# A change to a kernel

A Trainium2 kernel in raw Bass. Each change is traced through the code before it is run; then its result is given, and at the end why.

## The inputs

From the reference program:

~~~python
kernel_name = 'mk_adj_preln_d4_adj_r2_2c6823'
~~~

The reference program's inputs, by name, type and shape:

~~~text
x: float32 [4096, 256]
adj: float32 [4096, 4096]
L0_gnn_weightr: float32 [256, 256]
L0_gnn_weightd: float32 [256, 256]
L0_gnn_bias: float32 [256]
L1_gnn_W: float32 [256, 256]
L1_gnn_b: float32 [256]
L2_gnn_W: float32 [256, 256]
L2_gnn_b: float32 [256]
L3_gnn_W: float32 [256, 256]
L3_gnn_b: float32 [256]
~~~

## The kernel

This version passes the check below.

~~~python
import concourse.bass as bass
from concourse import mybir
from contextlib import ExitStack
P = 128
N = 4096
C = 256
T = N // P
KT = C // P
CHUNK = 512
CT = CHUNK // P
NCH = N // CHUNK
STREAMED = 3
STAGES = 3
BURST = 7
LENGTHS = (8, 10, 12, 14, 14, 14, 20, 21, 28, 28)
H_BOUND = C ** 0.5
G_SCALE = 2.0 ** 15 / H_BOUND
H_SCALE = 2.0 ** 10
LN_EPS = 1e-5
LEAK = 0.01
F32 = mybir.dt.float32
F16 = mybir.dt.float16
F8 = mybir.dt.float8e4
I32 = mybir.dt.int32
ALU = mybir.AluOpType
ACT = mybir.ActivationFunctionType
AX = mybir.AxisListType
def plan_partials():
    halves = [(ch, 0) for ch in range(STREAMED, NCH)] + [(ch, 1) for ch in reversed(range(STREAMED, NCH))]
    units = [(ch, c, n) for (ch, c), n in zip(halves[-len(LENGTHS):], LENGTHS)]
    bursts, u, at = [], 0, 0
    for j in range(T):
        there = 2 * (j // 2) + 2
        steps = []
        while len(steps) < BURST and u < len(units) and at < min(units[u][2], there):
            steps.append((u, at))
            at += 1
        if u < len(units) and at == units[u][2]:
            u, at = u + 1, 0
        bursts.append(steps)
    assert u == len(units)
    return units, bursts
def build(nc, x_in, adj, wr, wd, b0, w1t, b1, w2t, b2, w3, b3, out):
    ctx = ExitStack()
    with ctx:
        def sb(name, shape, dt):
            return ctx.enter_context(nc.sbuf_tensor(name, shape, dt))
        def sem(name):
            return ctx.enter_context(nc.semaphore(name))
        x_dram = nc.dram_tensor("x_between_layers", (N, C), F32, kind="Internal").ap()
        g_dram = nc.dram_tensor("g_next", (NCH, P, CT * 2 * C), F16, kind="Internal").ap()
        units, bursts = plan_partials()
        first_left = {(ch, c): n for ch, c, n in units}
        partial_dram = nc.dram_tensor("partial_sums", (len(units), P, CHUNK), F32, kind="Internal").ap()
        a8 = sb("a8", [P, T, N], F8)
        g = sb("g", [P, T, 2, C], F16)
        arena = sb("arena", [P, 4 * (N // 2)], F32)
        stage = arena[:, 0:STAGES * (N // 2)].rearrange("p (s n) -> p s n", s=STAGES)
        def part(first, words):
            return arena[:, first:first + words]
        CW = CT * C
        pooledT = part(0, 2 * CW).rearrange("p (b k n) -> p b k n", b=2, k=KT)
        pooled_parts = part(0, 2 * CW).bitcast(F16).rearrange("p (b s k n) -> p b s k n", b=2, s=2, k=KT)
        x = part(2 * CW, 2 * CW).rearrange("p (b t c) -> p b t c", b=2, t=CT)
        update = part(4 * CW, CW).rearrange("p (t c) -> p t c", t=CT)
        gfull = part(5 * CW, CW).rearrange("p (t c) -> p t c", t=CT)
        g_out = part(6 * CW, CW).bitcast(F16).rearrange("p (t s c) -> p t s c", t=CT, s=2)
        w_raw = part(4 * CW, 3 * KT * C).rearrange("p (l k n) -> p l k n", l=3, k=KT)
        partial_out = part(6 * CW, CW).rearrange("p (b n) -> p b n", b=2)
        partial_in = part(7 * CW, CW).rearrange("p (k n) -> p k n", k=KT)
        w_in_raw = part(7 * CW, 2 * KT * C).rearrange("p (w k n) -> p w k n", w=2, k=KT)
        diag = part(7 * CW, CW // 2).bitcast(F16).rearrange("p (b t n) -> p b t n", b=2, t=CT)
        odd_diag = part(7 * CW + CW // 2, CT * P).rearrange("p (t n) -> p t n", t=CT)
        slots = sb("slots", [P, 6, KT, C], F32)
        y0 = slots[:, 0]
        x_pairs = slots[:, 1:3]
        w_in = slots[:, 3:5].rearrange("p w k n -> p (w k n)").bitcast(F16) \
            .rearrange("p (w s k n) -> p w s k n", w=2, s=2, k=KT)
        hT = slots[:, 5].rearrange("p a c -> p (a c)").bitcast(F16) \
            .rearrange("p (s k b n) -> p s k b n", s=2, k=KT, b=2)
        w_proj = slots[:, 0:4].rearrange("p l k n -> p (l k n)").bitcast(F16) \
            .rearrange("p (l s k n) -> p l s k n", l=4, s=2, k=KT)
        bias = slots[:, 4:6].rearrange("p s a c -> p (s a) c")
        ident = sb("ident", [P, P], F32)
        rowsum = sb("rowsum", [P, T, 2], F32)
        deg1 = sb("deg1", [P, T], F32)
        deg = sb("deg", [P, T], F32)
        deg_bits = sb("deg_bits", [P, T], I32)
        deg_odd = sb("deg_odd", [P, T], F32)
        deg_even = sb("deg_even", [P, T], F32)
        dinv1 = sb("dinv1", [P, T], F32)
        dinv = sb("dinv", [P, T], F32)
        out_scale = sb("out_scale", [P, 4, T], F32)
        g_scale = sb("g_scale", [P, 4, T], F32)
        wmax_part = sb("wmax_part", [P, 1], F32)
        wmax = sb("wmax", [P, 2], F32)
        maxes_part = sb("maxes_part", [P, 4], F32)
        maxes = sb("maxes", [P, 4], F32)
        w_unit = sb("w_unit", [P, 2, 3], F32)
        pooled_unit = sb("pooled_unit", [P, 2], F32)
        stats = sb("stats", [P, CT, 6], F32)
        mv = sb("mv", [P, CT, 2], F32)
        radicand = sb("radicand", [P, CT], F32)
        root = sb("root", [P, CT], F32)
        y0_scale = sb("y0_scale", [P, 2], F32)
        ln_scale = sb("ln_scale", [P, CT], F32)
        ln_bias = sb("ln_bias", [P, CT], F32)
        newton_a = sb("newton_a", [P, T], F32)
        newton_b = sb("newton_b", [P, T], F32)
        bank = [ctx.enter_context(nc.psum_tensor(f"bank{k}", [P, CHUNK], F32)) for k in range(8)]
        def acc(ch):
            k = 2 * ((ch + 1) % 2)
            return bank[k], bank[k + 1]
        def acc_streamed(ch):
            return bank[2 * ch], bank[2 * ch + 1]
        def y_of(ch, q):
            return bank[4 + 2 * ((ch + 1) % 2) + q // 2][:, (q % 2) * C:(q % 2 + 1) * C]
        partial_bank, input_bank = bank[6], bank[7]
        w_in_loaded = sem("w_in_loaded")
        bias_in = sem("bias_in")
        proj_in = sem("proj_in")
        x_pair_in = [sem("x_pair_in0"), sem("x_pair_in1")]
        stage_in = [sem(f"stage_in{s}") for s in range(STAGES)]
        partial_copied = sem("partial_copied")
        partial_stored = [sem("partial_stored0"), sem("partial_stored1")]
        partial_loaded = sem("partial_loaded")
        partial_added = sem("partial_added")
        partial_summed = sem("partial_summed")
        x_in_sb = [sem("x_in_sb0"), sem("x_in_sb1")]
        x_stored = [sem("x_stored0"), sem("x_stored1")]
        g_spilled = sem("g_spilled")
        g_in = [sem(f"g_in{k}") for k in range(NCH)]
        ident_made = sem("ident_made")
        wmax_part_made = sem("wmax_part_made")
        wmax_made = sem("wmax_made")
        diag_added = sem("diag_added")
        a8_made = sem("a8_made")
        streamed = sem("streamed")
        h_made = sem("h_made")
        hT_done = sem("hT_done")
        hT_copied = sem("hT_copied")
        hT_low = sem("hT_low")
        w_in_made = sem("w_in_made")
        y0_done = sem("y0_done")
        g0_made = sem("g0_made")
        maxes_part_made = sem("maxes_part_made")
        maxes_made = sem("maxes_made")
        pooled_unit_made = sem("pooled_unit_made")
        w_proj_made = sem("w_proj_made")
        acc_done = sem("acc_done")
        group_used = sem("group_used")
        diag_patched = sem("diag_patched")
        pooled_made = sem("pooled_made")
        pooled_hi = sem("pooled_hi")
        pooled_lo = sem("pooled_lo")
        last_y_done = sem("last_y_done")
        last_x_made = sem("last_x_made")
        y_done = sem("y_done")
        y_read = sem("y_read")
        tanh_in = sem("tanh_in")
        tanh_done = sem("tanh_done")
        gfull_made = sem("gfull_made")
        ln_made = sem("ln_made")
        hi_made = sem("hi_made")
        g_made = sem("g_made")
        x_made = sem("x_made")
        odd_made = sem("odd_made")
        odd_diag_made = sem("odd_diag_made")
        diag_made = sem("diag_made")
        waits_past = sem("waits_past")
        dve_step = sem("dve_step")
        pool_step = sem("pool_step")
        block = ctx.enter_context(nc.Block())
        x_in_pairs = x_in.rearrange("(i b p) c -> i p b c", p=P, b=2)
        def chunks_of(a):
            return a.rearrange("(n t p) c -> n p t c", p=P, t=CT)
        def partials_up_to(ch):
            return sum(1 for uch, _, _ in units if uch <= ch)
        copied_behind = {j: [] for j in range(T)}
        for j, steps in enumerate(bursts):
            for u, at in steps:
                if at == units[u][2] - 1:
                    copied_behind[min(j + 3, T - 1)].append(u)
        def buffer_of(ch):
            return ch % 2 if ch < NCH - 1 else 0
        def wait_past(eng, sem_, value):
            eng.wait_ge(sem_, value)
            if not isinstance(value, int):
                eng.sem_inc(waits_past, 1)
        @block.sync
        def _(sp):
            sp.dma_start(x_pairs[:, 0], x_in_pairs[0]).then_inc(x_pair_in[0], 16)
            def load_blocks(m, blocks, first):
                for k in range(2 * blocks):
                    if not (first and k < STAGES):
                        sp.wait_ge(a8_made, m * 6 + (k + 1 - STAGES))
                    sp.dma_start(stage[:, k % STAGES, :],
                                 adj[bass.ds((m * 3 + k // 2) * P, P), (k % 2) * (N // 2):(k % 2 + 1) * (N // 2)]) \
                        .then_inc(stage_in[k % STAGES], 16)
                    if first and k == 0:
                        for i, w in enumerate((wr, wd)):
                            sp.dma_start(w_in_raw[:, i], w.rearrange("(k p) n -> p k n", p=P)).then_inc(w_in_loaded, 16)
                    if first and k == 1:
                        sp.dma_start(x_pairs[:, 1], x_in_pairs[1]).then_inc(x_pair_in[1], 16)
            load_blocks(0, 3, True)
            with nc.sync.Fori(1, T // 3) as m:
                load_blocks(m, 3, False)
            load_blocks(T // 3, T % 3, False)
            sp.wait_ge(a8_made, 2 * T)
            for k, w in enumerate((w1t, w2t, w3)):
                sp.dma_start(w_raw[:, k], w.rearrange("(k p) n -> p k n", p=P)).then_inc(proj_in, 16)
            for b in range(2):
                sp.dma_start(x[:, b], chunks_of(x_in)[b]).then_inc(x_in_sb[b], 16)
            sp.wait_ge(y0_done, T // 2)
            for l, b in enumerate((b0, b1, b2, b3)):
                sp.dma_start(bias[:, l, :], b.rearrange("(a c) -> a c", a=1).to_broadcast([P, C])) \
                    .then_inc(bias_in, 16)
            def after_chunk(layer, ch, b, src, src_ch):
                n = ch + layer * NCH
                sp.wait_ge(x_made, n + 1)
                sp.dma_start(chunks_of(x_dram if layer < 3 else out)[ch], x[:, b]).then_inc(x_stored[b], 16)
                if layer < 3:
                    sp.wait_ge(g_made, n + 1)
                    g_flat = g_out.rearrange("p t s c -> p (t s c)")
                    if isinstance(ch, int) and ch == NCH - 1:
                        sp.wait_ge(acc_done, (layer + 1) * NCH - STREAMED)
                        sp.dma_start(g[:, ch * CT:].rearrange("p t s c -> p (t s c)"), g_flat).then_inc(g_in[ch], 16)
                    else:
                        sp.dma_start(g_dram[ch], g_flat).then_inc(g_spilled, 16)
                if src is not None:
                    sp.wait_ge(x_stored[b], (ch - b) * 8 + (16 + layer * (NCH // 2) * 16))
                    sp.dma_start(x[:, b], chunks_of(src)[src_ch]).then_inc(x_in_sb[b], 16)
            for ch in range(NCH):
                after_chunk(0, ch, ch % 2, x_in if ch < NCH - 2 else x_dram, (ch + 2) % NCH)
            for layer in range(1, 4):
                src = x_dram
                with nc.sync.Fori(0, NCH // 2 - 1) as pair:
                    for b in range(2):
                        after_chunk(layer, pair * 2 + b, b, src, pair * 2 + (b + 2))
                for b in range(2 if layer < 3 else 1):
                    after_chunk(layer, NCH - 2 + b, b, x_dram if layer < 3 else None, b)
            for q in range(CT):
                sp.wait_ge(last_x_made, q + 1)
                sp.dma_start(chunks_of(out)[NCH - 1, :, q, :], x[:, 1, q, :]).then_inc(x_stored[1], 16)
            sp.wait_ge(x_stored[0], 16 * 4 * (NCH // 2))
            sp.wait_ge(x_stored[1], 16 * (4 * (NCH // 2) + CT - 1))
        @block.gpsimd
        def _(pool):
            pool.memset(ident[:, :], 0.0).then_inc(pool_step, 1)
            pool.wait_ge(pool_step, 1)
            pool.affine_select(out=ident[:, :], in_=ident[:, :], compare_op=ALU.not_equal, fill=1.0,
                               base=0, pattern=[[-1, P]], channel_multiplier=1).then_inc(ident_made, 1)
            pool.wait_ge(wmax_part_made, 1)
            pool.partition_all_reduce(wmax[:, 0:1], wmax_part[:, 0:1], P,
                                      bass.bass_isa.ReduceOp.max).then_inc(wmax_made, 1)
            pool.wait_ge(ident_made, 1)
            for j in range(T):
                pool.wait_ge(a8_made, 2 * j + 2)
                at = a8[:, j, j * P:(j + 1) * P]
                pool.tensor_tensor(at, at, ident[:, :], ALU.add, saturate=False).then_inc(diag_added, 1)
                if j == T - 1:
                    pool.wait_ge(maxes_part_made, 2)
                    pool.partition_all_reduce(maxes[:, :], maxes_part[:, :], P, bass.bass_isa.ReduceOp.max) \
                        .then_inc(maxes_made, 1)
                for u in copied_behind[j]:
                    pool.wait_ge(partial_copied, u + 1)
                    pool.dma_start(partial_dram[u], partial_out[:, u % 2, :]).then_inc(partial_stored[u % 2], 16)
            def load_partials(ch):
                for u, (uch, c, _) in enumerate(units):
                    if uch == ch:
                        pool.wait_ge(partial_stored[u % 2], 16 * (u // 2 + 1))
                        pool.dma_start(partial_in[:, c, :], partial_dram[u]).then_inc(partial_loaded, 16)
            def add_partials(ch):
                pool.wait_ge(partial_loaded, 16 * partials_up_to(ch))
                pool.wait_ge(pooled_made, 2 * (ch + 1))
                for c in range(KT):
                    if (ch, c) in first_left:
                        at = pooledT[:, buffer_of(ch), c, :]
                        pool.tensor_tensor(at, at, partial_in[:, c, :], ALU.add).then_inc(partial_added, 1)
                if ch + 1 < NCH:
                    pool.wait_ge(partial_added, partials_up_to(ch))
                    load_partials(ch + 1)
            def patch_diagonal(layer, ch):
                if layer == 0 and ch < STREAMED:
                    pool.wait_ge(streamed, T)
                else:
                    pool.wait_ge(acc_done, layer * NCH + ch + 1 - STREAMED)
                if layer == 2:
                    pool.tensor_tensor(odd_diag[:, :, :], ident.rearrange("p (a n) -> p a n", a=1).to_broadcast([P, CT, P]),
                                       deg_odd[:, ch * CT:(ch + 1) * CT].rearrange("p (t a) -> p t a", a=1)
                                       .to_broadcast([P, CT, P]), ALU.mult).then_inc(odd_diag_made, 1)
                    pool.wait_ge(odd_diag_made, ch + 1)
                for q in range(CT):
                    at = a8[:, ch * CT + q, (ch * CT + q) * P:(ch * CT + q + 1) * P]
                    last = pool.tensor_tensor(at, at, odd_diag[:, q, :] if layer == 2 else ident[:, :],
                                              ALU.subtract if layer == 0 else ALU.add, saturate=False)
                    if layer == 2 and q == CT - 1:
                        last.then_inc(diag_patched, 1)
                        pool.wait_ge(diag_patched, 2 * NCH + ch + 1)
                        return
                last.then_inc(diag_patched, 1)
            def bring_back(layer, k):
                group = g[:, k * CT:(k + 1) * CT].rearrange("p t s c -> p (t s c)")
                pool.wait_ge(group_used, layer * (NCH - 1) + k + 1)
                pool.wait_ge(g_spilled, 16 * (layer * (NCH - 1) + k + 1))
                pool.dma_start(group, g_dram[k]).then_inc(g_in[k], 16)
            load_partials(STREAMED)
            pool.wait_ge(odd_made, 1)
            for layer in range(3):
                for ch in range(NCH - 1):
                    if layer == 0 and ch >= STREAMED:
                        add_partials(ch)
                    patch_diagonal(layer, ch)
                for k in range(NCH - 1):
                    if layer == 0 and k == NCH - 3:
                        add_partials(NCH - 1)
                    bring_back(layer, k)
                patch_diagonal(layer, NCH - 1)
        @block.tensor
        def _(pe):
            def transpose_h(i):
                pe.wait_ge(h_made, i + 1)
                for k in range(KT):
                    for b in range(2):
                        last = nc.tensor.transpose(input_bank[:, (k * 2 + b) * P:(k * 2 + b + 1) * P],
                                                   x_pairs[:, i % 2, b, k * P:(k + 1) * P], ident[:, :])
                last.then_inc(hT_done, 1)
            def input_product(i):
                pe.wait_ge(hT_low, i + 1)
                for b in range(2):
                    for k in range(KT):
                        for h, w in ((0, 0), (0, 1), (1, 0)):
                            last = nc.tensor.matmul(input_bank[:, b * C:(b + 1) * C], hT[:, h, k, b, :],
                                                    w_in[:, i // (T // 4), w, k, :],
                                                    start=(k == 0 and h + w == 0), stop=(k == KT - 1 and h == 1))
                last.then_inc(y0_done, 1)
            def pool_half(bank_, ch, c, j, first, last):
                for s in range(2):
                    done = nc.tensor.matmul(bank_[:, :], g[:, j, s, c * P:(c + 1) * P],
                                            a8[:, j, ch * CHUNK:(ch + 1) * CHUNK],
                                            start=(first and s == 0), stop=(last and s == 1))
                return done
            def pool_block(banks, ch, j, last_block=True):
                for c in range(KT):
                    done = pool_half(banks[c], ch, c, j, j == 0, last_block and j == T - 1)
                return done
            def partial_burst(steps):
                for u, j in steps:
                    ch, c, n = units[u]
                    if j == 0 and u > 0:
                        pe.wait_ge(partial_copied, u)
                    done = pool_half(partial_bank, ch, c, j, j == 0, j == n - 1)
                    if j == n - 1:
                        done.then_inc(partial_summed, 1)
            pe.wait_ge(ident_made, 1)
            transpose_h(0)
            pe.wait_ge(w_in_made, 1)
            input_product(0)
            for i in range(T // 2):
                pe.wait_ge(g0_made, i + 1)
                if i + 1 < T // 2:
                    transpose_h(i + 1)
                for b in range(2):
                    j = 2 * i + b
                    pe.wait_ge(diag_added, j + 1)
                    for ch in range(STREAMED):
                        last = pool_block(acc_streamed(ch), ch, j)
                    last.then_inc(streamed, 1)
                    partial_burst(bursts[j])
                    if b == 0 and i + 1 < T // 2:
                        input_product(i + 1)
            def early(ch):
                return min(first_left.get((ch, c), 0) for c in range(KT)) + 10
            def pool_chunk(layer, ch, n, before, diagonal):
                if layer is not None:
                    wait_past(pe, diag_patched, (layer - 1) * NCH + (ch + 1))
                last_of_layer = ch == NCH - 1
                done, groups = None, 0
                for j in range(T):
                    if layer is not None and j % CT == 0:
                        wait_past(pe, g_in[j // CT], layer * 16)
                    if layer is None:
                        for c in range(KT):
                            first = first_left.get((ch, c), 0)
                            if j >= first:
                                done = pool_half(acc(ch)[c], ch, c, j, j == first, j == T - 1)
                    else:
                        done = pool_block(acc(ch), ch, j, last_block=not diagonal)
                    passed = (j + 1) // CT
                    if last_of_layer and done is not None and groups < passed < NCH and not diagonal:
                        done.then_inc(group_used, passed - groups)
                        groups = passed
                    for at, step in before:
                        if j == at:
                            step()
                if diagonal:
                    for q in range(CT):
                        for c in range(KT):
                            for s in range(2):
                                done = nc.tensor.matmul(
                                    acc(ch)[c][:, q * P:(q + 1) * P],
                                    g[:, ch * CT + q, s, c * P:(c + 1) * P], diag[:, ch % 2, q, :],
                                    start=False, stop=(q == CT - 1 and s == 1))
                done.then_inc(acc_done, 1)
            def project_tile(y, q, k, parity, weights):
                for p, w in ((0, 0), (0, 1), (1, 0)):
                    done = nc.tensor.matmul(y, pooled_parts[:, parity, p, k, q * P:(q + 1) * P], weights[:, w, k, :],
                                            start=(k == 0 and p + w == 0), stop=(k == KT - 1 and p == 1))
                return done
            def project(ch, n, weights):
                pe.wait_ge(pooled_lo, n * 2 - (2 * NCH - 4))
                pe.wait_ge(y_read, n - 1)
                for q in range(CT):
                    for k in range(KT):
                        done = project_tile(y_of(ch, q), q, k, ch % 2, weights)
                done.then_inc(y_done, 1)
            def untranspose(ch):
                pe.wait_ge(pooled_made, ch * 2 + 2)
                if ch >= STREAMED:
                    pe.wait_ge(partial_added, partials_up_to(ch))
                if ch == 0:
                    pe.wait_ge(partial_copied, len(units))
                if ch == 1:
                    pe.wait_ge(pooled_made, 2 * STREAMED)
                if ch >= 2:
                    pe.wait_ge(y_read, ch - 1)
                for q in range(CT):
                    for k in range(KT):
                        done = nc.tensor.transpose(y_of(ch, q)[:, k * P:(k + 1) * P],
                                                   pooledT[:, buffer_of(ch), k, q * P:(q + 1) * P], ident[:, :])
                done.then_inc(y_done, 1)
            for ch in range(STREAMED, NCH):
                if ch == STREAMED:
                    pe.wait_ge(pooled_made, 2)
                    before = [(2, lambda: untranspose(0)), (8, lambda: untranspose(1)),
                              (16, lambda: untranspose(2))]
                    pool_chunk(None, ch, None, before, False)
                else:
                    pool_chunk(None, ch, ch, [(early(ch), lambda: untranspose(ch - 1))], False)
            def pool_layer(layer, diagonal):
                for ch in range(NCH):
                    n = layer * NCH + ch
                    w = w_proj[:, layer - 1] if ch == 0 else w_proj[:, layer]
                    before = [(3 if ch > 0 else 6, lambda: project(ch - 1, n - 1, w))]
                    if diagonal:
                        before.append((T - 1, lambda: pe.wait_ge(diag_made, ch + 1)))
                    pool_chunk(layer, ch, n, before, diagonal)
            pe.wait_ge(w_proj_made, 1)
            with nc.tensor.Fori(1, 3) as layer:
                pool_layer(layer, False)
            pool_layer(3, True)
            pe.wait_ge(y_read, 4 * NCH - 1)
            pe.wait_ge(pooled_lo, 2 * 3 * NCH + 1)
            for q in range(CT):
                project_tile(bank[4 + q][:, 0:C], q, 0, (NCH - 1) % 2, w_proj[:, 3])
            pe.wait_ge(pooled_lo, 2 * 3 * NCH + 2)
            for q in range(CT):
                done = project_tile(bank[4 + q][:, 0:C], q, 1, (NCH - 1) % 2, w_proj[:, 3])
                done.then_inc(last_y_done, 1)
        @block.scalar
        def _(act):
            def convert(j):
                for h in range(2):
                    k = 2 * j + h
                    act.wait_ge(stage_in[k % STAGES], 16 * (k // STAGES + 1))
                    nc.scalar.activation(a8[:, j, h * (N // 2):(h + 1) * (N // 2)], stage[:, k % STAGES, :],
                                         ACT.Copy, accum_out=rowsum[:, j, h:h + 1], saturate=False) \
                        .then_inc(a8_made, 1)
            def copy_hT(i):
                act.wait_ge(hT_done, i + 1)
                if i > 0:
                    act.wait_ge(y0_done, i)
                nc.scalar.activation(hT[:, 0].rearrange("p k b n -> p (k b n)"), input_bank[:, :], ACT.Relu) \
                    .then_inc(hT_copied, 1)
                if i + 2 < T // 2:
                    act.dma_start(x_pairs[:, i % 2], x_in_pairs[i + 2]).then_inc(x_pair_in[i % 2], 16)
            for j in range(T):
                convert(j)
                if j == 0:
                    copy_hT(0)
                for u in copied_behind[j]:
                    act.wait_ge(partial_summed, u + 1)
                    if u >= 2:
                        act.wait_ge(partial_stored[u % 2], 16 * (u // 2))
                    nc.scalar.copy(partial_out[:, u % 2, :], partial_bank[:, :]).then_inc(partial_copied, 1)
                if j % 2 == 0 and j > 0:
                    copy_hT(j // 2)
            act.wait_ge(streamed, T)
            for ch in range(STREAMED):
                if ch == 2:
                    act.wait_ge(y_done, 1)
                for c in range(KT):
                    nc.scalar.copy(pooledT[:, ch % 2, c, :], acc_streamed(ch)[c][:, :]).then_inc(pooled_made, 1)
            def copy_pooled(ch):
                act.wait_ge(acc_done, ch - (STREAMED - 1))
                act.wait_ge(y_done, ch if ch == NCH - 1 else ch - 1)
                for c in range(KT):
                    nc.scalar.copy(pooledT[:, buffer_of(ch), c, :], acc(ch)[c][:, :]).then_inc(pooled_made, 1)
            def pooled_high(parity, n, src=None):
                act.wait_ge(y_done, n - 1)
                for c in range(KT):
                    nc.scalar.activation(pooled_parts[:, parity, 0, c, :], src[c] if src else acc(parity)[c][:, :],
                                         ACT.Copy, scale=pooled_unit[:, 1:2]).then_inc(pooled_hi, 1)
            def g_hi(layer, n):
                if layer == 3:
                    return
                if layer == 2:
                    act.wait_ge(tanh_in, n - (2 * NCH - 1))
                    nc.scalar.activation(update[:, :, :], update[:, :, :], ACT.Tanh).then_inc(tanh_done, 1)
                if layer == 0 and n < NCH - 1:
                    act.wait_ge(ln_made, n + 1)
                    for q in range(CT):
                        last = nc.scalar.activation(gfull[:, q, :], x[:, n % 2, q, :], ACT.Relu,
                                                    bias=ln_bias[:, q:q + 1], scale=ln_scale[:, q:q + 1])
                    last.then_inc(gfull_made, 1)
                act.wait_ge(gfull_made, n + 1)
                if layer > 0 or not isinstance(n, int) or n > 0:
                    act.wait_ge(g_spilled, n * 16 - layer * 16)
                nc.scalar.activation(g_out[:, :, 0, :], gfull[:, :, :], ACT.Relu).then_inc(hi_made, 1)
            for b in range(2):
                act.wait_ge(partial_stored[b], 16 * ((len(units) + 1 - b) // 2))
            copied_after = {0: 3, 1: 4, 2: 5, 4: 6, 5: 7}
            for ch in range(NCH):
                if ch == NCH - 2:
                    act.wait_ge(pooled_unit_made, 1)
                    act.wait_ge(partial_added, len(units))
                    pooled_high((NCH - 1) % 2, NCH - 1, [pooledT[:, buffer_of(NCH - 1), c, :] for c in range(KT)])
                g_hi(0, ch)
                if ch in copied_after:
                    copy_pooled(copied_after[ch])
            for layer in range(1, 4):
                if layer < 3:
                    act.wait_ge(g_in[NCH - 1], 16 * layer)
                with nc.scalar.Fori(0, NCH // 2) as pair:
                    for b in range(2):
                        n = pair * 2 + (layer * NCH + b)
                        act.wait_ge(acc_done, n - (STREAMED - 1))
                        pooled_high(b, n)
                        g_hi(layer, n)
        @block.vector
        def _(dve):
            class Steps:
                def __init__(self):
                    self.base, self.taken = 0, 0
                def after(self, ins, before_norm=False):
                    ins.then_inc(dve_step, 1)
                    self.taken += 1
                    if before_norm:
                        wait_past(dve, dve_step, self.base + self.taken)
                    else:
                        dve.wait_ge(dve_step, self.base + self.taken)
                def loop(self, start, stop, body, per_pass):
                    total = self.base + self.taken
                    with nc.vector.Fori(start, stop) as i:
                        self.base = (i - start) * per_pass + total
                        self.taken = 0
                        body(i)
                        assert self.taken == per_pass, (self.taken, per_pass)
                    self.base = 0
                    self.taken = total + per_pass * (stop - start)
            st = Steps()
            after = st.after
            V = nc.vector
            def rsqrt(dst, src, a, b):
                after(V.tensor_scalar(a.bitcast(I32), src.bitcast(I32), 1, None, ALU.logical_shift_right))
                after(V.tensor_scalar(dst.bitcast(I32), a.bitcast(I32), -1.0, float(0x5f3759df),
                                      ALU.mult, ALU.add))
                for _ in range(3):
                    after(V.tensor_tensor(a, dst, dst, ALU.mult))
                    after(V.scalar_tensor_tensor(b, a, -0.5, src, ALU.mult, ALU.mult))
                    after(V.scalar_tensor_tensor(dst, b, 1.5, dst, ALU.add, ALU.mult))
            RSQRT_STEPS = 11
            def norm_stats(tiles, n, var_out, factor=1.0):
                for q in range(n):
                    last = V.bn_stats(stats[:, q, :], tiles[:, q, :])
                after(last, before_norm=True)
                for q in range(n):
                    last = V.bn_aggr(mv[:, q, :], stats[:, q, :])
                after(last)
                after(V.tensor_scalar(var_out, mv[:, 0:n, 1], LN_EPS, factor, ALU.add, ALU.mult))
            def pair_step(i, parity, norm, weigh):
                if norm:
                    tiles = x_pairs[:, parity]
                    wait_past(dve, x_pair_in[parity], (i - parity) * 8 + 16)
                    norm_stats(tiles, 2, radicand[:, 2:4], H_SCALE ** -2)
                if weigh:
                    dve.wait_ge(hT_copied, i)
                    V.scalar_tensor_tensor(hT[:, 1].rearrange("p k b n -> p (k b n)"), input_bank[:, :], 0.0,
                                           hT[:, 0].rearrange("p k b n -> p (k b n)"), ALU.max, ALU.subtract) \
                        .then_inc(hT_low, 1)
                if weigh:
                    cols = bass.ds((i - 1) * 2, 2)
                    dve.wait_ge(a8_made, i * 4)
                    after(V.scalar_tensor_tensor(radicand[:, 0:2], rowsum[:, cols, 0], 1.0, rowsum[:, cols, 1],
                                                 ALU.add, ALU.add))
                    V.tensor_copy(deg1[:, cols], radicand[:, 0:2])
                used = slice(0 if weigh else 2, 4 if norm else 2)
                rsqrt(root[:, used], radicand[:, used], newton_a[:, used], newton_b[:, used])
                if norm:
                    for b in range(2):
                        last = V.tensor_scalar(tiles[:, b, :], tiles[:, b, :], mv[:, b, 0:1],
                                               root[:, 2 + b:3 + b], ALU.subtract, ALU.mult)
                    last.then_inc(h_made, 1)
                if weigh:
                    V.tensor_copy(dinv1[:, cols], root[:, 0:2])
                    after(V.tensor_scalar(y0_scale[:, :], root[:, 0:2], 2.0 / C / H_SCALE, None, ALU.mult))
                    dve.wait_ge(y0_done, i)
                    for b in range(2):
                        last = V.tensor_scalar(y0[:, b, :], input_bank[:, b * C:(b + 1) * C],
                                               y0_scale[:, b:b + 1], None, ALU.mult)
                    after(last)
                    pair = g[:, cols]
                    after(V.tensor_copy(pair[:, :, 0, :], y0[:, :, :]))
                    V.tensor_tensor(pair[:, :, 1, :], y0[:, :, :], pair[:, :, 0, :], ALU.subtract) \
                        .then_inc(g0_made, 1)
                    dve.wait_ge(g0_made, i)
            pair_step(0, 0, True, False)
            dve.wait_ge(w_in_loaded, 16 * 2)
            V.tensor_reduce(wmax_part[:, 0:1], w_in_raw.rearrange("p w k n -> p (w k n)"), AX.X, ALU.max,
                            apply_absolute_value=True).then_inc(wmax_part_made, 1)
            dve.wait_ge(wmax_made, 1)
            after(V.tensor_scalar(wmax[:, 0:1], wmax[:, 0:1], C * 2.0 ** -15, 1e-30, ALU.mult, ALU.max))
            after(V.reciprocal(wmax[:, 1:2], wmax[:, 0:1]))
            after(V.tensor_scalar(wmax[:, 1:2], wmax[:, 1:2], C / 2, None, ALU.mult))
            after(V.tensor_scalar(w_in[:, :, 0], w_in_raw[:, :], wmax[:, 1:2], None, ALU.mult))
            V.scalar_tensor_tensor(w_in[:, :, 1], w_in_raw[:, :], wmax[:, 1:2], w_in[:, :, 0],
                                   ALU.mult, ALU.subtract).then_inc(w_in_made, 1)
            dve.wait_ge(h_made, 1)
            pair_step(1, 1, True, True)
            st.loop(1, T // 4, lambda m: [pair_step(m * 2 + b, b, True, True) for b in range(2)],
                    2 * (3 + 1 + RSQRT_STEPS + 3))
            pair_step(T // 2, 0, False, True)
            after(V.tensor_scalar(deg[:, :], deg1[:, :], -1.0, 1.0, ALU.add, ALU.max))
            V.tensor_reduce(maxes_part[:, 3:4], deg[:, :], AX.X, ALU.max).then_inc(maxes_part_made, 1)
            dve.wait_ge(proj_in, 16 * 3)
            V.tensor_reduce(maxes_part[:, 0:3], w_raw.rearrange("p l k n -> p l (k n)"), AX.X, ALU.max,
                            apply_absolute_value=True).then_inc(maxes_part_made, 1)
            V.tensor_scalar(out_scale[:, 0, :], dinv1[:, :], wmax[:, 0:1], None, ALU.mult)
            rsqrt(dinv[:, :], deg[:, :], newton_a[:, :], newton_b[:, :])
            V.tensor_scalar(out_scale[:, 1, :], dinv[:, :], 1.0 / G_SCALE, None, ALU.mult)
            V.tensor_scalar(out_scale[:, 2, :], dinv1[:, :], 1.0 / G_SCALE, None, ALU.mult)
            after(V.reciprocal(newton_a[:, :], deg[:, :]))
            V.tensor_scalar(out_scale[:, 3, :], newton_a[:, :], 1.0 / G_SCALE, None, ALU.mult)
            V.tensor_scalar(g_scale[:, 1, :], dinv[:, :], G_SCALE, None, ALU.mult)
            V.tensor_scalar(g_scale[:, 2, :], dinv1[:, :], G_SCALE, None, ALU.mult)
            V.memset(g_scale[:, 3, :], G_SCALE)
            after(V.tensor_copy(deg_bits[:, :], deg[:, :]))
            after(V.tensor_scalar(deg_bits[:, :], deg_bits[:, :], 1, None, ALU.bitwise_and))
            V.tensor_copy(deg_odd[:, :], deg_bits[:, :]).then_inc(odd_made, 1)
            dve.wait_ge(odd_made, 1)
            after(V.tensor_tensor(deg_even[:, :], deg[:, :], deg_odd[:, :], ALU.subtract))
            after(V.memset(w_proj[:, 0], 0.0))
            for k in range(KT):
                V.tensor_copy(w_proj[:, 0, 0, k, k * P:(k + 1) * P], ident[:, :])
            dve.wait_ge(maxes_made, 1)
            V.tensor_scalar(w_unit[:, 0, :], maxes[:, 0:3], 2.0 ** -14, 1e-30, ALU.mult, ALU.max)
            after(V.tensor_scalar(pooled_unit[:, 0:1], maxes[:, 3:4], 1.0, 2.0, ALU.add, ALU.mult))
            V.reciprocal(pooled_unit[:, 1:2], pooled_unit[:, 0:1]).then_inc(pooled_unit_made, 1)
            after(V.reciprocal(w_unit[:, 1, :], w_unit[:, 0, :]))
            for l in range(3):
                V.tensor_scalar(out_scale[:, l + 1, :], out_scale[:, l + 1, :], w_unit[:, 0, l:l + 1],
                                pooled_unit[:, 0:1], ALU.mult, ALU.mult)
                last = V.tensor_scalar(w_proj[:, l + 1, 0], w_raw[:, l], w_unit[:, 1, l:l + 1], None, ALU.mult)
            V.tensor_scalar(out_scale[:, 0, T - CT:], out_scale[:, 0, T - CT:], pooled_unit[:, 0:1], None, ALU.mult)
            after(last)
            for l in range(3):
                last = V.scalar_tensor_tensor(w_proj[:, l + 1, 1], w_raw[:, l], w_unit[:, 1, l:l + 1],
                                              w_proj[:, l + 1, 0], ALU.mult, ALU.subtract)
            last.then_inc(w_proj_made, 1)
            dve.wait_ge(w_proj_made, 1)
            dve.wait_ge(bias_in, 16 * 4)
            def make_diag(ch, parity):
                for q in range(CT):
                    last = V.tensor_scalar(diag[:, parity, q, :], ident[:, :],
                                           deg_even[:, bass.ds(ch * CT + q, 1)], None, ALU.mult)
                last.then_inc(diag_made, 1)
            def scale_y(layer, ch, parity):
                n = ch + layer * NCH
                dve.wait_ge(y_done, n + 1)
                for q in range(CT):
                    last = V.scalar_tensor_tensor(update[:, q, :], y_of(parity, q),
                                                  out_scale[:, layer, bass.ds(ch * CT + q, 1)],
                                                  bias[:, layer, :], ALU.mult, ALU.add)
                last.then_inc(y_read, 1)
                dve.wait_ge(y_read, n + 1)
                if layer == 0:
                    after(V.scalar_tensor_tensor(update[:, :, :], update[:, :, :], LEAK, update[:, :, :],
                                                 ALU.mult, ALU.max))
            def new_x(layer, ch, parity):
                n = ch + layer * NCH
                xs = x[:, parity]
                if layer == 2:
                    V.tensor_copy(stats[:, 0, 0:1], update[:, CT - 1, 0:1]).then_inc(tanh_in, 1)
                    dve.wait_ge(tanh_done, ch + 1)
                dve.wait_ge(x_in_sb[parity], (n - parity) * 8 + 16)
                if layer == 3:
                    V.scalar_tensor_tensor(xs, update[:, :, :], 0.0, xs, ALU.max, ALU.add).then_inc(x_made, 1)
                    dve.wait_ge(x_made, n + 1)
                    return
                V.tensor_tensor(xs, update[:, :, :], xs, ALU.add).then_inc(x_made, 1)
                wait_past(dve, x_made, n + 1)
                norm_stats(xs, CT, radicand[:, 0:CT])
                rsqrt(root[:, 0:CT], radicand[:, 0:CT], newton_a[:, 0:CT], newton_b[:, 0:CT])
                after(V.tensor_tensor(ln_scale[:, :], root[:, 0:CT], g_scale[:, layer + 1, bass.ds(ch * CT, CT)],
                                      ALU.mult))
                if layer == 0 and ch < NCH - 1:
                    V.scalar_tensor_tensor(ln_bias[:, :], mv[:, :, 0], -1.0, ln_scale[:, :],
                                           ALU.mult, ALU.mult).then_inc(ln_made, 1)
                    return
                for q in range(CT):
                    last = V.tensor_scalar(gfull[:, q, :], xs[:, q, :], mv[:, q, 0:1],
                                           ln_scale[:, q:q + 1], ALU.subtract, ALU.mult)
                last.then_inc(gfull_made, 1)
            def g_lo(layer, ch):
                n = ch + layer * NCH
                dve.wait_ge(gfull_made, n + 1)
                dve.wait_ge(hi_made, n + 1)
                V.scalar_tensor_tensor(g_out[:, :, 1, :], gfull[:, :, :], 0.0, g_out[:, :, 0, :],
                                       ALU.max, ALU.subtract).then_inc(g_made, 1)
                dve.wait_ge(g_made, n + 1)
            def pooled_low(ch, parity, n, src=None):
                for c in range(KT):
                    dve.wait_ge(pooled_hi, n * 2 - (2 * NCH - 3 - c))
                    V.scalar_tensor_tensor(pooled_parts[:, parity, 1, c, :], src[c] if src else acc(ch)[c][:, :],
                                           pooled_unit[:, 1:2], pooled_parts[:, parity, 0, c, :],
                                           ALU.mult, ALU.subtract).then_inc(pooled_lo, 1)
            def finish(layer, ch, parity):
                pooled_low(parity, parity, ch + layer * NCH)
                scale_y(layer, ch, parity)
                new_x(layer, ch, parity)
                if layer < 3:
                    g_lo(layer, ch)
            scale_y(0, 0, 0)
            for ch in range(NCH):
                new_x(0, ch, ch % 2)
                if ch + 2 < NCH:
                    scale_y(0, ch + 1, (ch + 1) % 2)
                if ch + 2 == NCH:
                    pooled_low(ch + 1, (ch + 1) % 2, ch + 1, [pooledT[:, buffer_of(ch + 1), c, :] for c in range(KT)])
                g_lo(0, ch)
                if ch + 2 == NCH:
                    scale_y(0, ch + 1, (ch + 1) % 2)
            norm_steps = 3 + RSQRT_STEPS + 1
            finish_steps = [None, norm_steps, norm_steps, 0]
            for layer in range(1, 4):
                def pair_of_chunks(pair):
                    for b in range(2):
                        ch = pair * 2 + b
                        if layer == 3:
                            dve.wait_ge(acc_done, ch + (3 * NCH + 1 - STREAMED))
                        finish(layer, ch, b)
                        if layer == 3:
                            make_diag_ahead(ch, b)
                def make_diag_ahead(ch, b):
                    make_diag(ch + 2, b)
                if layer < 3:
                    st.loop(0, NCH // 2, pair_of_chunks, 2 * finish_steps[layer])
                else:
                    for b in range(2):
                        make_diag(b, b)
                    st.loop(0, NCH // 2 - 1, pair_of_chunks, 0)
                    finish(3, NCH - 2, 0)
            pooled_low(NCH - 1, (NCH - 1) % 2, 4 * NCH - 1)
            dve.wait_ge(x_in_sb[1], 16 * 4 * (NCH // 2))
            for q in range(CT):
                dve.wait_ge(last_y_done, q + 1)
                after(V.scalar_tensor_tensor(update[:, q, :], bank[4 + q][:, 0:C],
                                             out_scale[:, 3, T - CT + q:T - CT + q + 1], bias[:, 3, :],
                                             ALU.mult, ALU.add))
                V.scalar_tensor_tensor(x[:, 1, q, :], update[:, q, :], 0.0, x[:, 1, q, :], ALU.max, ALU.add) \
                    .then_inc(last_x_made, 1)
_INS = ["x", "adj", "L0_gnn_weightr", "L0_gnn_weightd", "L0_gnn_bias", "L1_gnn_W", "L1_gnn_b",
        "L2_gnn_W", "L2_gnn_b", "L3_gnn_W", "L3_gnn_b"]
def kernel(**inputs):
    import numpy as _np
    import concourse.bacc as _bacc
    from concourse import mybir as _mybir
    from concourse.bass_utils import run_bass_kernel_spmd as _run
    nc = _bacc.Bacc("TRN2", target_bir_lowering=False, num_devices=1)
    arrays, args = {}, []
    for name in _INS:
        a = _np.asarray(inputs[name])
        if name in ("L1_gnn_W", "L2_gnn_W"):
            a = a.T
        a = _np.ascontiguousarray(a)
        arrays[f"in_{name}"] = a
        args.append(nc.dram_tensor(f"in_{name}", a.shape, _mybir.dt.from_np(a.dtype), kind="ExternalInput").ap())
    out = nc.dram_tensor("out", (4096, 256), _mybir.dt.float32, kind="ExternalOutput").ap()
    build(nc, *args, out)
    r = _run(nc, [arrays], core_ids=[0])
    return r.results[0]["out"]
~~~

## The check

Each version is built for the chip and then run in the instruction-level simulator with its race detector on. The run must end, and the outputs must be finite and agree with the reference within bounds. A version can fail by a data race, a semaphore race, a deadlock, NaN or inf, wrong values, a read of memory that it has not written, or a refusal by the build. The simulator fills memory that was never written with NaN and refuses most reads of bytes that still belong to an earlier tile.

## Change 1, to the kernel above

~~~diff
--- before.py
+++ after.py
@@ -11,8 +11,8 @@
 NCH = N // CHUNK
 STREAMED = 3
 STAGES = 3
-BURST = 7
-LENGTHS = (8, 10, 12, 14, 14, 14, 20, 21, 28, 28)
+BURST = 8
+LENGTHS = (6, 6, 8, 10, 12, 14, 16, 24, 28, 31)
 H_BOUND = C ** 0.5
 G_SCALE = 2.0 ** 15 / H_BOUND
 H_SCALE = 2.0 ** 10
~~~

### Trace

1. The diff has one hunk with two constants. `BURST` 7→8 sets how many partial matmul pairs follow each streamed block. `LENGTHS` gives the blocks per unit, and through it `units`, `bursts`, `first_left`, `copied_behind` and `early`. Touched: bank 6 (`partial_bank`), the reads of `a8` and `g` in `partial_burst`, the semaphores `partial_summed`, `partial_copied`, `partial_stored`, `diag_added`, and the left-over trips of `pool_chunk`. No shape changes; there are still 10 units.

2. Units by hand: u0 (3,0) 6, u1 (4,0) 6, u2 (5,0) 8, u3 (6,0) 10, u4 (7,0) 12, u5 (7,1) 14, u6 (6,1) 16, u7 (5,1) 24, u8 (4,1) 28, u9 (3,1) 31.

3. Bursts, with `there = 2 * (j // 2) + 2`: u0 takes 2 each at j=0, 2, 4. u1 is whole at j=5 and u2 at j=6. u3 runs at 7–8, u4 at 9–10, u5 at 11–12, u6 at 13–14. u7 takes blocks 0–7 at j=15, 8–15 at 16, 16–17 at 17, 18–19 at 18, none at 19, 20–21 at 20, none at 21, 22–23 at 22. u8 runs at 23–26. u9 takes 0–7, 8–15, 16–23 at 27–29 and 24–30 at j=30. So `assert u == len(units)` holds.

4. Does the quicker succession of u0, u1, u2 deadlock? Copies sit behind conversions 7, 8, 9, 11, 13, 15, 17, 25, 29, 31. TensorE at j=5 needs `partial_copied` 1, from ScalarE after convert(7). Ahead of that is `copy_hT(3)`, needing `hT_done` 4 and `y0_done` 3; transpose_h(3) is issued at the start of i=2 and input_product(2) in i=1. TensorE at j=6 needs copy 2, after convert(8) and before `copy_hT(4)`. At j=7 it needs copy 3, after `copy_hT(4)`, whose `hT_done` 5 comes at the start of i=3 and whose `y0_done` 4 comes from i=2. u2's copy also needs `partial_stored[0]` 16, queued by Pool at j=7. No cycle.

5. Can a burst read an `a8` block before conversion? At j=20 it reads through block 21. `pe.wait_ge(g0_made, i + 1)` asks for 11, and pair_step(11) has passed `dve.wait_ge(a8_made, i * 4)` = 44, both halves of blocks 0–21. `g` is covered by the same wait, so conversion is ordered.

6. Is the diagonal add ordered too? Pool does `at = a8[:, j, j * P:(j + 1) * P]`, adds ident and increments `diag_added`. TensorE waits only `pe.wait_ge(diag_added, j + 1)`, while a burst at even j reaches block j+1. The extra block matters only when its diagonal lies in the unit's chunk, i.e. block//4 equals ch.
 u0–u6 stop before their chunk's diagonals (u6: chunk 6 starts at block 24, length 16). u8 (chunk 4, blocks 16–19, read at j=24–25) and u9 (chunk 3, blocks 12–15, read at j=28) come well after.

7. u7 is chunk 5, diagonal blocks 20–23. At j=20 the wait is `diag_added` ≥ 21, covering blocks 0–20. Step 21 then reads `a8[:, 21, 2560:3072]`; Pool's add for block 21 reads and writes columns 2688–2815, inside that range. At j=22 the wait is 23, and block 23's columns 2944–3071 are read likewise. Under the old length 21, blocks 14–20 were read at j=22 behind `diag_added` 23, so the last diagonal was covered.

8. Does another chain supply the order? Pool's add of block 21 waits `a8_made` 44, which only orders it after conversion. TensorE's last `partial_copied` wait before j=20 is 7, at u7's start, from ScalarE at j=17; ScalarE's newest Pool dependency there is `partial_stored[0]` 32 for u6 (a store of u4, Pool j=13). h, g0 and `y0_done` pass through VectorE and ScalarE with no Pool step for block 21. The Trainium skill's overview says engines run in parallel and synchronize only through semaphores, so read and add stay unordered in either direction.

9. Remaining places: `early` becomes 16, 18, 20, 22 for chunks 4–7 (chunk 4 has min 6, giving 16). Chunk 3's c=1 half has only j=31, with start at s=0 and stop at s=1. Chunk 7 begins at j=12, where `group_used` rises by 3 and then by 1s, total 7. These close.

10. Forecast: the schedule builds and does not block, and the first fault met is TensorE at j=20 reading block 21 of `a8` in chunk 5 with nothing ordering it against Pool's diagonal add; j=22 with block 23 repeats it. A missing identity term in the sum could follow, but the unordered access is there on every schedule, so a data race ranks first.

Verdict before the run: it fails with a data race (chance of passing: 4 in 100).

### Result

The version failed with a data race.

~~~text
RaceCondition: Single-core race (core 0)
READ(a8) without proper synchronization with prior op WRITE(a8) which is Pool instruction #39, but this READ is only synchronized with Pool instructions through #38.
Prior Instruction I-470 :  PL TensorTensor wait:S[a8_made]>=44 out=[dt.float8e4@a8_set+88704:[[131072, 128], [1, 128]]] in=[dt.float8e4@a8_set+88704:[[131072, 128], [1, 128]], dt.float32@ident_set:[[128, 128], [1, 128]]] op=AluOpType.add  update:S[diag_added]++1
Current Instruction I-1435 :  PE Matmult out=[dt.float32@bank6_set:[[512, 128], [1, 512]]] in=[dt.float8e4@a8_set+88576:[[131072, 128], [1, 512]], dt.float16@g_set+10880:[[16384, 128], [1, 128]]] start_tensor_calc=False stop_tensor_calc=False tile_size=(128, 128) tile_position=(0, 0) 
~~~

## Trying a fix

Step 7 found it. I-470's 88704 is 21·4096+2688, the diagonal add of block 21 behind `a8_made` 44; I-1435 reads from 88576, chunk 5, with `g` at 10880 = 21·512+128, so `c` is 1. `partial_burst` must await `diag_added` for its own block; block 23 likewise.

~~~diff
--- before.py
+++ after.py
@@ -350,4 +350,6 @@
                     if j == 0 and u > 0:
                         pe.wait_ge(partial_copied, u)
+                    if j // CT == ch:
+                        pe.wait_ge(diag_added, j + 1)
                     done = pool_half(partial_bank, ch, c, j, j == 0, j == n - 1)
                     if j == n - 1:
~~~

The new waits ask for 22 at burst 20 and 24 at burst 22, so the adds of blocks 21 and 23 come before their reads. Pool needs only `a8_made` 44 and 48, already reached behind `g0_made` 11 and 12, and its newest earlier store is u6's at j=17, whose sum ended at j=14. No cycle follows. The counts of `diag_added` stay unchanged. The remaining risk is a fault hidden in the left-over chunks, whose starts moved. Chance of passing: 91 in 100.

The patched version passed the check.

The pass confirms that the waits for 22 and 24 order Pool's adds of blocks 21 and 23, and that nothing else fails in the simulator; the patched version was not run on a chip. The patch cures the fault and keeps both constants. The same test also adds waits that are already met, for u7's blocks 20 and 22 and for u8 and u9. The reads of blocks 21 and 23, and the TensorE work behind them, can no longer overlap the adds of those blocks.

## Why change 1 failed

The deciding rule is from the Trainium skill's overview page: engines synchronize only through semaphores. The chain through `g0_made` orders only the conversion, so on a chip the matmul could read the block without its identity term. The run shows the missing order; it shows no wrong value. Before the change, u7 had 21 blocks: 14–20 were read at j=22 behind `diag_added` 23.

The trace in hindsight. Step 7 decided it and holds. Step 6 is false in "blocks 16–19, read at j=24–25": u8 takes 8–15 at j=24, so 16–19 are read at j=25 alone. Step 8 is false in "`partial_stored[0]` 32 for u6": `16 * (u // 2)` with u=6 gives 48. Neither changes the finding, since that store (u4, Pool j=13) comes well before block 21's add. The second place, block 23 at j=22, is not named by the message; the patched version guards it with the same wait. Its pass also supports step 4's closing of the deadlock in the simulator.

To carry over. When a change alters which data a consumer reads behind a given wait, recheck every producer of the block read ahead, here Pool's diagonal add as well as the conversion, against the semaphore value actually waited for.
